# Moving part of the window one-hot work from the vector engine to GpSimd, with the step-phase arena laid out anew and a spacer in the attention gather loop

A Trainium2 kernel in raw Bass, reviewed for correctness before it was run.

## The reference

~~~python
import numpy as np
import jax
import jax.numpy as jnp
def _softmax(x, axis=-1):
    return jax.nn.softmax(x, axis=axis)
def _gelu(x):
    return jax.nn.gelu(x, approximate=True)
def _silu(x):
    return jax.nn.silu(x)
def _sigmoid(x):
    return jax.nn.sigmoid(x)
def _layernorm(x, axis=-1, eps=1e-05):
    m = jnp.mean(x, axis=axis, keepdims=True)
    v = jnp.var(x, axis=axis, keepdims=True)
    return (x - m) / jnp.sqrt(v + eps)
def _scatter_add(tgt, idx, src, axis=0):
    return tgt.at[idx].add(src)
def _segment_sum(src, seg, n):
    return jax.ops.segment_sum(src, seg, n)
kernel_name = 'mk_gnn_resnorm_d2_gnn_r8_3687d6'
def setup_inputs(seed: int=0):
    np.random.seed(seed)
    _w = jnp.asarray
    def _rec_inputs():
        import jax
        import jax.numpy as jnp
        _gk = jax.random.key(seed)
        x = -0.000202 + 1 * jax.random.normal(jax.random.fold_in(_gk, 1), (12500, 64), jnp.float32)
        src = jax.random.randint(jax.random.fold_in(_gk, 2), (200000,), 0, 12500, jnp.int32)
        dst = jnp.minimum((12500 * jax.random.uniform(jax.random.fold_in(_gk, 3), (200000,)) ** 2.0).astype(jnp.int32), 99999)
        _o = jnp.argsort(dst, stable=True)
        src = src[_o]
        dst = dst[_o]
        edge_attr_64 = -8.16379e-05 + 0.999858 * jax.random.normal(jax.random.fold_in(_gk, 12), (200000, 64), jnp.float32)
        edge_weight = jax.random.uniform(jax.random.fold_in(_gk, 14), (200000,), jnp.float32, 0.0, 1)
        return (x, src, dst, edge_attr_64, edge_weight)
    x, src, dst, edge_attr_64, edge_weight = _rec_inputs()
    def _L0_gnn_setup():
        import jax, jax.numpy as jnp
        import numpy as np
        N = 12500
        E = 400000
        D = 64
        K = 10
        ALPHA = 0.1
        key = jax.random.key(seed)
        k1, k2, k3, k4 = jax.random.split(key, 4)
        feat = jax.random.normal(k1, (N, D), dtype=jnp.float32)
        src = jax.random.randint(k2, (E,), 0, N, dtype=jnp.int32)
        dst = jax.random.randint(k3, (E,), 0, N, dtype=jnp.int32)
        edge_weight = jax.random.uniform(k4, (E,), dtype=jnp.float32)
        return {'feat': feat, 'edge_weight': edge_weight, 'src': src, 'dst': dst}
    _L0_gnn_all = _L0_gnn_setup()
    _L0_gnn_in = {k: v for k, v in _L0_gnn_all.items() if k in ()}
    del _L0_gnn_all
    def _L1_gnn_setup():
        import jax, jax.numpy as jnp
        import numpy as np
        N = 12500
        NE = 200000
        IN_DIM = 64
        OUT_DIM = 64
        H = 8
        D = OUT_DIM // H
        key = jax.random.key(seed)
        ks = jax.random.split(key, 12)
        s = 1.0 / np.sqrt(IN_DIM)
        x = jax.random.normal(ks[0], (N, IN_DIM), jnp.float32)
        edge_attr = jax.random.normal(ks[1], (NE, IN_DIM), jnp.float32)
        edge_index = jax.random.randint(ks[2], (2, NE), 0, N, dtype=jnp.int32)
        WQ = jax.random.normal(ks[3], (IN_DIM, OUT_DIM), jnp.float32) * s
        WK = jax.random.normal(ks[4], (IN_DIM, OUT_DIM), jnp.float32) * s
        WE = jax.random.normal(ks[5], (IN_DIM, OUT_DIM), jnp.float32) * s
        WV = jax.random.normal(ks[6], (IN_DIM, OUT_DIM), jnp.float32) * s
        bQ = jax.random.normal(ks[7], (OUT_DIM,), jnp.float32) * 0.01
        bK = jax.random.normal(ks[8], (OUT_DIM,), jnp.float32) * 0.01
        bE = jax.random.normal(ks[9], (OUT_DIM,), jnp.float32) * 0.01
        bV = jax.random.normal(ks[10], (OUT_DIM,), jnp.float32) * 0.01
        return {'x': x, 'edge_attr': edge_attr, 'edge_index': edge_index, 'WQ': WQ, 'bQ': bQ, 'WK': WK, 'bK': bK, 'WE': WE, 'bE': bE, 'WV': WV, 'bV': bV}
    _L1_gnn_all = _L1_gnn_setup()
    _L1_gnn_in = {k: v for k, v in _L1_gnn_all.items() if k in ('WQ', 'bQ', 'WK', 'bK', 'WE', 'bE', 'WV', 'bV')}
    del _L1_gnn_all
    return {'x': x, 'src': src, 'dst': dst, 'edge_attr_64': edge_attr_64, 'edge_weight': edge_weight, 'L1_gnn_WQ': _L1_gnn_in['WQ'], 'L1_gnn_bQ': _L1_gnn_in['bQ'], 'L1_gnn_WK': _L1_gnn_in['WK'], 'L1_gnn_bK': _L1_gnn_in['bK'], 'L1_gnn_WE': _L1_gnn_in['WE'], 'L1_gnn_bE': _L1_gnn_in['bE'], 'L1_gnn_WV': _L1_gnn_in['WV'], 'L1_gnn_bV': _L1_gnn_in['bV']}
def reference(x, src, dst, edge_attr_64, edge_weight, L1_gnn_WQ, L1_gnn_bQ, L1_gnn_WK, L1_gnn_bK, L1_gnn_WE, L1_gnn_bE, L1_gnn_WV, L1_gnn_bV):
    import jax
    import jax.numpy as jnp
    def _L0_gnn_ref(feat, edge_weight, src, dst):
        import jax, jax.numpy as jnp
        import numpy as np
        N = 12500
        E = 400000
        D = 64
        K = 10
        ALPHA = 0.1
        n = feat.shape[0]
        loop = jnp.arange(n, dtype=src.dtype)
        s = jnp.concatenate([src, loop])
        d = jnp.concatenate([dst, loop])
        w = jnp.concatenate([edge_weight, jnp.ones((n,), feat.dtype)])
        deg_out = jax.ops.segment_sum(w, s, num_segments=n)
        deg_in = jax.ops.segment_sum(w, d, num_segments=n)
        inv_sqrt_out = jnp.where(deg_out > 0, jax.lax.rsqrt(deg_out), 0.0)
        inv_sqrt_in = jnp.where(deg_in > 0, jax.lax.rsqrt(deg_in), 0.0)
        wn = w * inv_sqrt_out[s] * inv_sqrt_in[d]
        feat_0 = feat
        def step(h, _):
            agg = jax.ops.segment_sum(h[s] * wn[:, None], d, num_segments=n)
            return ((1.0 - ALPHA) * agg + ALPHA * feat_0, None)
        h, _ = jax.lax.scan(step, feat, None, length=K)
        return h
    def _L1_gnn_ref(x, edge_attr, edge_index, WQ, bQ, WK, bK, WE, bE, WV, bV):
        import jax, jax.numpy as jnp
        import numpy as np
        N = 12500
        NE = 200000
        IN_DIM = 64
        OUT_DIM = 64
        H = 8
        D = OUT_DIM // H
        n = x.shape[0]
        Qh = (x @ WQ + bQ).reshape(n, H, D)
        Kh = (x @ WK + bK).reshape(n, H, D)
        Vh = (x @ WV + bV).reshape(n, H, D)
        Eh = (edge_attr @ WE + bE).reshape(-1, H, D)
        src = edge_index[0]
        dst = edge_index[1]
        inv_sqrt_d = jnp.float32(1.0 / np.sqrt(D))
        score = Kh[src] * Qh[dst] * inv_sqrt_d * Eh
        score = jnp.exp(jnp.clip(score.sum(-1, keepdims=True), -5.0, 5.0))
        msg = Vh[src] * score
        wV = jax.ops.segment_sum(msg, dst, num_segments=n)
        return wV.reshape(n, H * D)
    edge_index = jnp.stack([src, dst])
    x = _layernorm(x + _L0_gnn_ref(x, edge_weight, src, dst), axis=-1)
    x = _layernorm(x + _L1_gnn_ref(x, edge_attr_64, edge_index, L1_gnn_WQ, L1_gnn_bQ, L1_gnn_WK, L1_gnn_bK, L1_gnn_WE, L1_gnn_bE, L1_gnn_WV, L1_gnn_bV), axis=-1)
    return x
_drawn_inputs = setup_inputs
def setup_inputs(seed=0):
    import zlib
    import numpy as np
    out = dict(_drawn_inputs(seed))
    spreads = {}
    factors = {'L1_gnn_bQ': 5.164, 'L1_gnn_bK': 5.367, 'L1_gnn_bE': 4.801}
    for name, (base, spread) in spreads.items():
        noise = np.random.default_rng([zlib.crc32(name.encode()), seed]).standard_normal(out[name].shape)
        drawn = base * np.exp(spread * noise) if base else spread * noise
        out[name] = jnp.asarray(drawn.astype(out[name].dtype))
    for name, factor in factors.items():
        out[name] = (out[name] * factor).astype(out[name].dtype)
    return out
~~~

## The kernel before

This version passed the check below.

Parts that the change does not touch are left out, as marked.

~~~python
import math
from contextlib import ExitStack
import concourse.bass as bass
from concourse import mybir
F32 = mybir.dt.float32
BF16 = mybir.dt.bfloat16
I32 = mybir.dt.int32
U32 = mybir.dt.uint32
ALU = mybir.AluOpType
ACT = mybir.ActivationFunctionType
AX = mybir.AxisListType.X
P = 128
STEPS = 10
ALPHA = 0.1
EPS = 1e-5
HEADS = 8
GT = 4
GE = GT * P
CG = 4
CT = CG * GT
CE = CG * GE
NB = 10
ROUND = 12582912.0
TILES = 1568
PAIRS = TILES // 2
RUN = 8
DENSE_TILES = 980
DENSE_COLS = 5120
GROUP = 1024
TPI = 6
SLOTS = 18
ROWS = 7
DENSE_ITERS = 84
AGG = 16 * P
STREAMS = 4
CHUNKS = 7
LOAD_ROUNDS = 5
HOTS_FROM = 64
HB = 4
FAR = 33
LN_BLOCKS = 14
KVQ_BLOCKS = 7
EDGE_BUFS = 6
KV_BUFS = 4
ARENA = 29696
class Chain:
    def __init__(self, eng, sem, base=0):
        self.eng, self.sem, self.base, self.n = eng, sem, base, 0
    def __call__(self, ins):
        self.n += 1
        ins.then_inc(self.sem, 1)
        self.eng.wait_ge(self.sem, self.base + self.n)
def general(nc, ctx, sem, x, src, dst, edge_attr, edge_weight, WQ, bQ, WK, bK, WE, bE, WV, bV, out):
    N, D = x.shape
    E = src.shape[0]
    DH = D // HEADS
    NJ = -(-N // P // (2 * NB)) * 2 * NB
    NP = N // NJ
    assert NP * NJ == N and NP <= P
    assert NJ % (2 * NB) == 0 and D == 64 and DH * HEADS == D
    NT = P * NJ
    NCH = -(-E // CE)
    assert NCH % 2 == 0
    PAIRS = NCH // 2
    EP = NCH * CE
    NQ = EP // GE
    QB = -(-NQ // P)
    NT_TILES = NQ * GT
    WRAP = 2 * CG
    NODE_PAIRS = NJ // (2 * NB)
    NODE_BLOCKS = 2 * NODE_PAIRS
    ALL_PARTS = [(0, 5), (5, STEPS - 6), (STEPS - 1, 1)]
    assert all(n * PAIRS * 16 * CT < 65536 for _, n in ALL_PARTS)
    ZERO_ROW = EP
    QF = E // GE
    REST = E - QF * GE
    node_rows = nc.dram_tensor("any_node_rows", [NT, D], F32).ap()
    edge_rows = nc.dram_tensor("edge_rows", [EP + P, D], F32).ap()
    same_rows = nc.dram_tensor("same_rows", [(NQ + WRAP) * GE], BF16).ap()
    attr_rows = nc.dram_tensor("attr_rows", [EP, D], F32).ap()
    kv_rows = nc.dram_tensor("any_kv_rows", [NT, 2 * D], F32).ap()
    q_starts = nc.dram_tensor("q_starts", [EP + NT, D], F32).ap()
# ... lines 83 to 88 left out
    def sb(name, shape, dt=F32):
        return ctx.enter_context(nc.sbuf_tensor("any_" + name, shape, dt))
# ... lines 91 to 97 left out
    end_idx = sb("end_idx", [P, NJ + 2 * NB], I32)
    rows_in = sb("rows_in", [P, 2, CT, D])
    scaled = sb("scaled", [P, 2, CT, D])
    sums = sb("sums", [P, 2, CE])
# ... lines 102 to 133 left out
    same_nat = x_sb[:, 0:QB * GE // 2].bitcast(BF16).rearrange("p (r i) -> p r i", i=GE)
    src_pf = rows_in[:, :, :, :].rearrange("p a t f -> p (a t f)")[:, 0:NT_TILES]
    dst_pf = scaled[:, :, :, :].rearrange("p a t f -> p (a t f)")[:, 0:NT_TILES]
    digits = tmp[:, 0:4 * NT_TILES].rearrange("p (a t) -> p a t", a=4)
    src_hi, src_lo, dst_hi, dst_lo = (digits[:, a] for a in range(4))
    HOT = 2 * P + 3 * NJ
    HB = 4
    HOT_ITERS = NT_TILES // (8 * HB)
# ... lines 142 to 150 left out
    x1_ps_all = ctx.enter_context(nc.psum_tensor("any_banks", [P, 8, GE], F32))
# ... lines 152 to 201 left out
    S_ALL = EdgeSems("all", len(ALL_PARTS))
    S_ATT = EdgeSems("att", 1)
# ... lines 204 to 226 left out
    FREE_G = 2 * CG
    FREE_F = 2
    FREE_B = 2
    PG = 2 * CG
# ... lines 231 to 401 left out
    def run_act(act):
# ... lines 403 to 424 left out
        def copy_out(S, q, b, g):
            G = (q * 2 + b) * CG + g
# ... lines 427 to 458 left out
        def attr_copy(q, b, g):
            G = (q * 2 + b) * CG + g
# ... lines 461 to 484 left out
    def run_dve(dve):
# ... lines 486 to 498 left out
        dve.sem_inc(nat_ready, 1)
        v.tensor_tensor(same_nat, dst_f, prev_f, ALU.is_equal).then_inc(same_nat_ready, 1)
        n = 0
        for a, to in ((0, src_pf), (1, dst_pf), (2, w_p[:, 0:NT_TILES])):
# ... lines 503 to 583 left out
        def scan(S, q, b, g, bank):
            G = (q * 2 + b) * CG + g
# ... lines 586 to 663 left out
        def spread_queries(q, b, g):
            G = (q * 2 + b) * CG + g
# ... lines 666 to 674 left out
        EC = 6
# ... lines 676 to 719 left out
    def run_pe(pe):
# ... lines 721 to 754 left out
        def turn_back(S, q, b, g):
            G = (q * 2 + b) * CG + g
# ... lines 757 to 761 left out
        def turn_steps(S, F, parts):
            n_pairs = PAIRS - F
            for k0, n_steps in parts:
                with pe.Fori(0, n_steps) as kk:
                    k = kk + k0
                    def pair(i):
                        q = k * n_pairs + i
                        for b in range(2):
                            for g in range(CG):
                                G = (q * 2 + b) * CG + g
# ... lines 772 to 802 left out
        def project(q, b, g):
            G = (q * 2 + b) * CG + g
# ... lines 805 to 835 left out
def window_starts(E, N, top):
    runs, low = [], 0
    for s in range(0, PAIRS, RUN):
# ... lines 839 to 841 left out
        if first < low:
            first, slope = low, 0
        n = RUN if first + slope * (RUN - 1) <= top else max(0, (top - first) // slope + 1)
        if n:
            runs.append((s, n, first, slope))
        if n < RUN:
            runs.append((s + n, RUN - n, top, 0))
        low = first + slope * (RUN - 1) if n == RUN else top
    return runs
class EarlySems:
# ... lines 852 to 871 left out
def fast(nc, ctx, sem, flag, early, x, src, dst, edge_attr, edge_weight, WQ, bQ, WK, bK, WE, bE, WV, bV, out):
    N, D = x.shape
    E = src.shape[0]
    DH = D // HEADS
    assert D == 64 and DH * HEADS == D
    NB = -(-N // P)
    NT = NB * P
    LAST = N - (NB - 1) * P
    NQ = TILES // 4
    QB = -(-NQ // P)
    QF = E // GE
    REST = E - QF * GE
    FULL = (QB - 1) * P
    assert TILES * P >= E and 0 < REST < GE and QF >= FULL
    RUNS = window_starts(E, N, NT - P)
    BASE = [first + slope * r for _, n, first, slope in RUNS for r in range(n)]
    assert len(BASE) == PAIRS and all(a <= b <= a + P for a, b in zip(BASE, BASE[1:])) and BASE[-1] + P >= NT
    assert BASE[DENSE_TILES // 2 - 1] + P <= DENSE_COLS
    GROUPS = DENSE_COLS // GROUP
    ITERS = (TILES - DENSE_TILES) // TPI
    UNITS = NB * GROUPS
    DENSE_BLOCKS = DENSE_COLS // P
    FIRST_BLOCK = BASE[DENSE_TILES // 2] // P
    LATE = DENSE_BLOCKS - FIRST_BLOCK
    assert ITERS * TPI == TILES - DENSE_TILES and ITERS % 2 == 0 and DENSE_TILES % 2 == 0
    node_rows = [nc.dram_tensor(f"node_rows{h}", [NT, D], F32).ap() for h in range(2)]
    kv_rows = nc.dram_tensor("kv_rows", [NT, 2 * D], F32).ap()
    q_rows = nc.dram_tensor("q_rows", [NT, D], F32).ap()
    key_rows = nc.dram_tensor("key_rows", [TILES * P], F32).ap()
    dense = nc.dram_tensor("dense", [(GROUPS * NT + 1) * GROUP, 1], F32).ap()
    dense_v = dense.rearrange("(r c) o -> r (c o)", c=GROUP)
    def sb(name, shape, dt=F32):
        return ctx.enter_context(nc.sbuf_tensor(name, shape, dt))
    x_sb = sb("x_sb", [P, NB * D])
    u_sb = sb("u_sb", [P, NB * D])
    src_idx = sb("src_idx", [P, TILES], I32)
    w_tab = sb("w_tab", [P, TILES])
    rel = sb("rel", [P, TILES])
    ident = sb("ident", [P, P])
    halves = sb("halves", [P, D])
    iota_f = sb("iota_f", [P, P])
    earlier = sb("earlier", [P, P])
    blank = sb("blank", [P, GROUP])
    ones = sb("ones", [P, P])
    spare = sb("spare", [P, STREAMS])
    inv_out = sb("inv_out", [P, NB])
    inv_in9 = sb("inv_in9", [P, NB])
    out_scale = sb("out_scale", [P, NB])
    w_kvq = sb("w_kvq", [D + 1, 3 * D])
    w_e2 = sb("w_e2", [P, 2 * D])
    e_bias = sb("e_bias", [1, 8 * D])
    bad = sb("bad", [P, 4])
    deg = sb("deg", [P, 2, NB])
    root = sb("root", [P, 2, NB])
    fix = sb("fix", [P, 2, NB])
    arena = sb("arena", [P, ARENA])
    banks = ctx.enter_context(nc.psum_tensor("banks", [P, 8, 512], F32))
    class Carver:
        def __init__(self):
            self.at = 0
        def __call__(self, *shape, dt=F32):
            n = math.prod(shape)
            z = arena[:, self.at:self.at + n]
            self.at += n
            assert self.at <= ARENA
            z = z if dt == F32 else z.bitcast(dt)
            if len(shape) == 1:
                return z
            names = "abcd"[:len(shape)]
            return z.rearrange(f"p ({' '.join(names)}) -> p {' '.join(names)}", **dict(zip(names[1:], shape[1:])))
    carve = Carver()
    base = carve(TILES)
# ... lines 944 to 950 left out
    block_w = carve(TILES, 2)
    key = carve(DENSE_TILES)
    dense_idx = carve(DENSE_TILES, dt=I32)
    add_idx = carve(DENSE_TILES, dt=I32)
    add_w = carve(DENSE_TILES)
    rows1 = carve(2, STREAMS, LOAD_ROUNDS * P)
    repeats = carve(STREAMS)
    keep = carve(STREAMS, dt=I32)
    elsewhere = carve(STREAMS, dt=I32)
    junk = carve(2 * STREAMS, P)
    hot_lo = carve(2, HB, P)
    hot_hi = carve(2, HB, NB)
    hot_hw = carve(2, HB, NB)
    hot_dst = carve(2, HB, P)
    rows0 = u_sb[:, 0:2 * STREAMS * LOAD_ROUNDS * P].rearrange("p (a s e) -> p a s e", a=2, s=STREAMS)
    row_in = [rows0, rows1]
    nat_i = u_sb[:, 0:3 * QB * GE].rearrange("p (a r i) -> p a r i", a=3, i=GE)
    src_nat, dst_nat, w_nat = nat_i[:, 0].bitcast(I32), nat_i[:, 1].bitcast(I32), nat_i[:, 2]
    nat_f = x_sb[:, 0:3 * QB * GE].rearrange("p (a r i) -> p a r i", a=3, i=GE)
    src_nf, dst_nf, key_nf = nat_f[:, 0], nat_f[:, 1], nat_f[:, 2]
    key_ni, low_ni = nat_f[:, 0].bitcast(I32), nat_f[:, 1].bitcast(I32)
    carve = Carver()
    agg = carve(AGG)
    ring = carve(SLOTS, GROUP)
    rows_in = carve(ROWS, TPI, D)
    hot = carve(2, TPI, P)
    dense_sum = carve(GROUPS, 512)
    carry = carve(LATE, D)
    steps_end = carve.at
    carve = Carver()
    carve(AGG)
    kv_in = carve(KV_BUFS, 8, 2 * D)
    attr_in = carve(EDGE_BUFS, 8, D)
    q_in = carve(EDGE_BUFS, 4, D)
    dst_in = carve(EDGE_BUFS, 8 * P, dt=I32)
    dst_end = carve(8 * P, dt=I32)
    edges_end = carve.at
    pick = carve(2, 8 * P)
    put = carve(2, 8, P)
    prod = carve(8, D)
    msg = carve(2, 8, D)
    score = carve(2, 8, HEADS)
    attrT = carve(2, 4 * P)
    base_p = carve(TILES)
# ... lines 995 to 1006 left out
    tail_cleared = sem("tail_cleared")
    x_loaded = sem("x_loaded")
    rows_loaded = [sem("rows_loaded0"), sem("rows_loaded1")]
    rows_done = sem("rows_done")
    summed = sem("summed")
    adds_ready = sem("adds_ready")
    added = [sem(f"added{s}") for s in range(STREAMS)]
    hots_made = sem("hots_made")
    hots_scaled = sem("hots_scaled")
    hots_used = sem("hots_used")
    roots_in = sem("roots_in")
    roots_out = sem("roots_out")
    node_init = sem("node_init")
    unit_loaded = [sem(f"unit_loaded{n}") for n in range(SLOTS)]
    unit_used = sem("unit_used")
    node_stored = sem("node_stored")
    gathered = [sem(f"gathered{n}") for n in range(ROWS)]
    hot_made = sem("hot_made")
    scattered = sem("scattered")
    window_added = sem("window_added")
    window_read = sem("window_read")
    turned = sem("turned")
    sum_copied = sem("sum_copied")
    sum_turned = sem("sum_turned")
    sum_read = sem("sum_read")
    updated = sem("updated")
    step_vec = sem("step_vec")
    ln_vec = sem("ln_vec")
    ln_in = sem("ln_in")
    ln_root = sem("ln_root")
    x1_made = sem("x1_made")
    x1_turned = sem("x1_turned")
    x1_copied = sem("x1_copied")
    kvq_made = sem("kvq_made")
    kvq_copied = sem("kvq_copied")
    kvq_stored = [sem("kvq_stored0"), sem("kvq_stored1")]
    kv_gathered = [sem(f"kv_gathered{n}") for n in range(KV_BUFS)]
# ... lines 1044 to 1062 left out
    def windows(first_pair, n, per):
        win, off = [], []
        for i in range(n):
            b = BASE[first_pair + i * per:first_pair + (i + 1) * per]
            win.append((b[0], min(b[-1] + P, NT) - b[0]))
            off.append([z - b[0] for z in b])
            assert b[-1] + P - b[0] <= 256
        return win, off
    def finished(win, first_block):
        done, b = [[] for _ in win], first_block
        for i in range(len(win)):
            upto = win[i + 1][0] if i + 1 < len(win) else NT
            while b < NB and (b + 1) * P <= upto:
                done[i].append(b)
# ... lines 1077 to 1080 left out
    WIN, OFF = windows(DENSE_TILES // 2, ITERS, TPI // 2)
    DONE = finished(WIN, FIRST_BLOCK)
    ATT = TILES // 8
    A_WIN, A_OFF = windows(0, ATT, 4)
    A_DONE = finished(A_WIN, 0)
    GROUP_AT = {DENSE_ITERS + 2 * g: g for g in range(GROUPS)}
    UNIT_AT = [n * DENSE_ITERS // UNITS for n in range(UNITS)]
    BLOCK_AT = [(i + DENSE_BLOCKS) % NB for i in range(NB)]
    UPDATES = []
# ... lines 1090 to 1097 left out
    UPDATED_AT = {}
    for n, (kind, i, what) in enumerate(UPDATES):
        for b in (what if kind == "tail" else range(what * 8, what * 8 + 8)):
            UPDATED_AT[b] = n
            last_use = max(UNIT_AT[m] for m in range(UNITS) if BLOCK_AT[m // GROUPS] == b)
            assert last_use <= i - (kind == "dense")
    assert len(UPDATED_AT) == NB
    ROUNDS = DENSE_TILES // STREAMS
    CHUNK = ROUNDS // CHUNKS
    assert CHUNK * CHUNKS == ROUNDS and CHUNK % LOAD_ROUNDS == 0
    LOADS = ROUNDS // LOAD_ROUNDS
    HOT_BATCHES = TILES // HB
# ... lines 1110 to 1112 left out
    def att_buf(a):
        return dst_end if a == ATT - 1 else dst_in[:, a % EDGE_BUFS, :]
    def flag_sp(sp):
        sp.wait_ge(pads_set, 1)
        for a, nat in ((dst, dst_nat), (src, src_nat), (edge_weight, w_nat)):
            done = w_loaded if a is edge_weight else nat_loaded
            sp.dma_start(nat[:, 0:QB - 1, :], a[0:FULL * GE].rearrange("(r p i) -> p r i", p=P, i=GE)).then_inc(done, 16)
            sp.dma_start(nat[0:QF - FULL, QB - 1, :], a[FULL * GE:QF * GE].rearrange("(p i) -> p i", i=GE)).then_inc(done, 16)
            sp.dma_start(nat[QF - FULL:QF - FULL + 1, QB - 1, 0:REST], a[QF * GE:E].rearrange("(p i) -> p i", p=1)).then_inc(done, 16)
    def run_sp(sp):
# ... lines 1123 to 1152 left out
        for k in range(STEPS):
            for m in range(UNITS):
                n = k * UNITS + m
                j, g = BLOCK_AT[m // GROUPS], m % GROUPS
                if n >= SLOTS:
                    sp.wait_ge(unit_used, n + 1 - SLOTS)
                at = 1 + g * NT + j * P
                sp.dma_start(ring[:, n % SLOTS, :], dense_v[at:at + P, :]).then_inc(unit_loaded[n % SLOTS], 16)
        for n in range(NB // KVQ_BLOCKS):
            sp.wait_ge(kvq_copied, n + 1)
# ... lines 1163 to 1195 left out
    def flag_pool(pool):
        pool.memset(ident[:, :], 0.0)
        pool.memset(halves[:, :], 0.0)
        pool.memset(earlier[:, :], 1.0)
        pool.iota(iota_f[:, :], pattern=[[1, P]], base=0, channel_multiplier=0, allow_small_or_imprecise_dtypes=True)
        pool.iota(spare[:, :], pattern=[[P, STREAMS]], base=0, channel_multiplier=1, allow_small_or_imprecise_dtypes=True)
        pool.memset(ones[:, :], 1.0).then_inc(consts, 1)
# ... lines 1203 to 1213 left out
    def run_pool(pool):
        gp = nc.gpsimd
        for r in range(ROUNDS):
            c = r // CHUNK
            if r % CHUNK == 0:
                top = BASE[min((c + 1) * CHUNK * STREAMS, DENSE_TILES) // 2 - 1] + P - 1
                for g in range(top // GROUP + 1):
                    pool.wait_ge(dense_cleared[g], 32 if g == 0 else 16)
                if r:
                    for s in range(STREAMS):
                        pool.wait_ge(added[s], 16 * r)
            pool.wait_ge(adds_ready, r + 1)
            for s, t in enumerate(round_tiles(r)):
                if r % CHUNK:
                    pool.wait_ge(added[s], 16 * r)
                gp.indirect_dma_start(out=dense, out_offset=bass.IndirectOffsetOnAxis(ap=add_idx[:, t:t + 1].bitcast(U32), axis=0),
                                     in_=add_w[:, t:t + 1], in_offset=None, compute_op=ALU.add).then_inc(added[s], 16)
        for k in range(STEPS):
            pool.wait_ge(node_stored, 16 * (1 + k * len(UPDATES)))
            for i in range(ITERS):
                n = k * ITERS + i
                if n >= ROWS:
                    pool.wait_ge(scattered, n + 1 - ROWS)
                for s in range(TPI):
                    t = DENSE_TILES + i * TPI + s
                    gp.indirect_dma_start(out=rows_in[:, n % ROWS, s, :], out_offset=None, in_=node_rows[k % 2],
                                         in_offset=bass.IndirectOffsetOnAxis(ap=src_idx[:, t:t + 1].bitcast(U32), axis=0)).then_inc(gathered[n % ROWS], 16)
        pool.wait_ge(steps_done, 1)
        base_v = base_p.rearrange("p (r u) -> p r u", u=2)
        for at, n, first, slope in RUNS:
            last = pool.iota(base_v[:, at:at + n, :], pattern=[[slope, n], [0, 2]], base=first, channel_multiplier=1, allow_small_or_imprecise_dtypes=True)
        last.then_inc(att_tables, 1)
        for b in range(2):
            pool.wait_ge(kvq_stored[b], 16 * (NB // KVQ_BLOCKS))
        for a in range(ATT):
            if a >= KV_BUFS:
                pool.wait_ge(msg_made, a + 1 - KV_BUFS)
            for s in range(8):
                t = a * 8 + s
                gp.indirect_dma_start(out=kv_in[:, a % KV_BUFS, s, :], out_offset=None, in_=kv_rows,
                                     in_offset=bass.IndirectOffsetOnAxis(ap=src_idx[:, t:t + 1].bitcast(U32), axis=0)).then_inc(kv_gathered[a % KV_BUFS], 16)
    def flag_act(act):
        act.wait_ge(blank_set, 1)
        act.dma_start(dense_v[0:1, :], blank[0:1, :]).then_inc(dense_cleared[0], 16)
        for g in range(GROUPS):
            at = 1 + g * NT
            act.dma_start(dense_v[at:at + NT, :].rearrange("(j p) c -> p j c", p=P), blank[:, :].unsqueeze(1).broadcast_to([P, NB, GROUP])).then_inc(dense_cleared[g], 16)
    def run_act(act):
        for n in range(HOT_BATCHES):
            act.wait_ge(hots_made, n + 1)
            if n >= 2:
                act.wait_ge(hots_used, n - 1)
            for t in range(HB):
                col = n * HB + t
                last = nc.scalar.activation(hot_hw[:, n % 2, t, :], hot_hi[:, n % 2, t, :], ACT.Copy, scale=w_tab[:, col:col + 1])
            last.then_inc(hots_scaled, 1)
        act.wait_ge(roots_in, 1)
        nc.scalar.activation(root[:, :, :], deg[:, :, :], ACT.Sqrt).then_inc(roots_out, 1)
        act.wait_ge(node_init, 1)
        act.dma_start(node_rows[0].rearrange("(j p) f -> p j f", p=P), u_sb[:, :].rearrange("p (j f) -> p j f", f=D)).then_inc(node_stored, 16)
        for k in range(STEPS):
# ... lines 1275 to 1278 left out
            for n, (kind, i, what) in enumerate(UPDATES):
# ... lines 1280 to 1286 left out
                act.wait_ge(updated, k * len(UPDATES) + n + 1)
                j0, m = (what * 8, 8) if kind == "dense" else (what[0], len(what))
                act.dma_start(to[j0 * P:(j0 + m) * P, :].rearrange("(j p) f -> p j f", p=P), u_sb[:, j0 * D:(j0 + m) * D].rearrange("p (j f) -> p j f", f=D)).then_inc(node_stored, 16)
        kvq_at = 0
# ... lines 1291 to 1303 left out
        for a in range(ATT + 3):
            if a < ATT:
                act.wait_ge(clipped, a + 1)
                nc.scalar.activation(score[:, a % 2, :, :], score[:, a % 2, :, :], ACT.Exp).then_inc(exp_made, 1)
                if a + 2 < ATT:
                    copy_attr(a + 2)
            for c in Y_AFTER[a - 1] if a else []:
                act.wait_ge(ln_in, NB // LN_BLOCKS + c + 1)
                nc.scalar.activation(stat[:, 0, :], stat[:, 1, :], ACT.Sqrt).then_inc(ln_root, 1)
# ... lines 1313 to 1327 left out
    Y_AFTER = [[] for _ in range(ATT + 2)]
# ... lines 1329 to 1336 left out
    def flag_dve(dve):
# ... lines 1338 to 1345 left out
        v.tensor_copy(src_nf, src_nat).then_inc(nat_floats, 1)
        for n, to in enumerate((dst_f, src_f, w_tab[:, :])):
            to_v = to.rearrange("p (q u) -> p u q", u=4)
            for r in range(QB):
# ... lines 1350 to 1355 left out
        v.memset(bad[:, :], 0.0)
        link(v.tensor_tensor(rel[:, :], dst_f, base, ALU.subtract))
        half, edge = E // P, E % P
        v.memset(rel[:, half + 1:TILES], 0.0)
# ... lines 1360 to 1374 left out
    def run_dve(dve, linked):
# ... lines 1376 to 1378 left out
        v.tensor_copy(src_idx[:, :], src_f)
        d = slice(0, DENSE_TILES)
        link(v.memset(junk, 0.0))
        link(v.tensor_scalar(tmp_i[:, d], dst_i[:, d], GROUP.bit_length() - 1, None, ALU.logical_shift_right))
# ... lines 1383 to 1409 left out
        link(v.tensor_tensor(dst_f, dst_f, src_f, ALU.subtract))
        link(v.tensor_tensor(block_w[:, :, 1], dst_f, w_tab[:, :], ALU.mult))
        link(v.tensor_tensor(block_w[:, :, 0], w_tab[:, :], block_w[:, :, 1], ALU.subtract))
        def hots(n):
            if n >= 2:
                dve.wait_ge(hots_used, n - 1)
            at = slice(n * HB, (n + 1) * HB)
            def is_digit(to, digit, size):
                return v.tensor_tensor(to, iota_f[:, 0:size].unsqueeze(1).broadcast_to([P, HB, size]), digit[:, at].unsqueeze(2).broadcast_to([P, HB, size]), ALU.is_equal)
            is_digit(hot_hi[:, n % 2], src_hi, NB)
            is_digit(hot_lo[:, n % 2], src_lo, P)
            is_digit(hot_dst[:, n % 2], dst_lo, P).then_inc(hots_made, 1)
        made = 0
        for rnd in range(ROUNDS):
# ... lines 1424 to 1429 left out
            for s, t in enumerate(round_tiles(rnd)):
                v.scalar_tensor_tensor(junk[:, s, :], rows[:, 0, s, e], key[:, t:t + 1], rows[:, 1, s, e], ALU.is_equal, ALU.mult, accum_out=add_w[:, t:t + 1])
                last = v.scalar_tensor_tensor(junk[:, STREAMS + s, :], rows[:, 0, s, e], key[:, t:t + 1], earlier[:, :], ALU.is_equal, ALU.mult, accum_out=repeats[:, s:s + 1])
            last.then_inc(rows_done, 1)
            dve.wait_ge(rows_done, rnd + 1)
# ... lines 1435 to 1456 left out
        fin(v.tensor_scalar(deg[:, :, :], deg[:, :, :], 1e-30, None, ALU.max))
        dve.sem_inc(roots_in, 1)
        dve.wait_ge(roots_out, 1)
        fin(v.reciprocal(root[:, :, :], root[:, :, :]))
        fin(v.tensor_tensor(fix[:, :, :], root[:, :, :], root[:, :, :], ALU.mult))
        fin(v.tensor_tensor(fix[:, :, :], fix[:, :, :], deg[:, :, :], ALU.mult))
        fin(v.tensor_scalar(fix[:, :, :], fix[:, :, :], -0.5, 1.5, ALU.mult, ALU.add))
        fin(v.tensor_tensor(root[:, :, :], root[:, :, :], fix[:, :, :], ALU.mult))
        v.tensor_tensor(inv_in9[:, :], inv_in9[:, :], root[:, 1, :], ALU.mult)
        fin(v.tensor_tensor(inv_out[:, :], inv_out[:, :], root[:, 0, :], ALU.mult))
        dve.wait_ge(x_loaded, 32)
        v.tensor_copy(out_scale[:, :], inv_out[:, :])
        v.tensor_copy(banks[:, 7, 0:P], iota_f[:, :])
        fin(v.tensor_tensor(by_node(u_sb, 0, NB), by_node(x_sb, 0, NB), spread(inv_out[:, :], NB), ALU.mult))
        dve.sem_inc(node_init, 1)
        iota_ps = banks[:, 7, 0:P]
        def hot_windows(n):
            k, i = divmod(n, ITERS)
            for s in range(TPI):
                t = DENSE_TILES + i * TPI + s
                last = v.tensor_scalar(hot[:, n % 2, s, :], iota_ps, rel[:, t:t + 1], w_tab[:, t:t + 1], ALU.is_equal, ALU.mult)
            last.then_inc(hot_made, 1)
        def add_window(k, i):
            n = k * ITERS + i
            win = banks[:, 5 + i % 2, :]
            first, size = WIN[i]
            old = WIN[i - 1][0] + WIN[i - 1][1] if i else first
            dve.wait_ge(scattered, n + 1)
            if n:
                dve.wait_ge(window_added, n)
            if i == 0 and first % P:
                for o, at, m in pieces(first - first % P, first, AGG):
                    v.memset(agg[:, at:at + m], 0.0)
            for o, at, m in pieces(first, old, AGG):
                last = v.tensor_tensor(agg[:, at:at + m], win[:, o:o + m], agg[:, at:at + m], ALU.add)
            for o, at, m in pieces(old, first + size, AGG):
                last = v.tensor_copy(agg[:, at:at + m], win[:, old - first + o:old - first + o + m])
            last.then_inc(window_added, 1)
        step = Chain(dve, step_vec, fin.n)
# ... lines 1496 to 1504 left out
        for k in range(STEPS):
            if k == STEPS - 1:
                v.memset(out_scale[:, :], 1.0)
            for i in range(ITERS + 2):
# ... lines 1509 to 1513 left out
                if i < ITERS:
                    add_window(k, i)
                done = DONE[i - 2] if i >= 2 else []
                if done:
                    dve.wait_ge(turned, sum(1 for z in DONE if z) * k + sum(1 for z in DONE[:i - 1] if z))
# ... lines 1519 to 1567 left out
        for b in range(2):
            dve.wait_ge(kvq_stored[b], 16 * (NB // KVQ_BLOCKS))
        norm(v.tensor_copy(iota_ps, iota_f[:, :]))
        def picks(a):
            dve.wait_ge(win_loaded[a % EDGE_BUFS], 80 * (a // EDGE_BUFS + 1))
# ... lines 1573 to 1575 left out
            t = slice(a * 8, a * 8 + 8)
            v.tensor_tensor(pick[:, a % 2, :].rearrange("p (t e) -> p t e", e=P), att_buf(a).rearrange("p (t e) -> p t e", e=P), base_p[:, t].unsqueeze(2).broadcast_to([P, 8, P]), ALU.is_equal).then_inc(pick_made, 1)
            v.tensor_tensor(put[:, a % 2, :, :], iota_ps.unsqueeze(1).broadcast_to([P, 8, P]), rel[:, t].unsqueeze(2).broadcast_to([P, 8, P]), ALU.is_equal).then_inc(pick_made, 1)
        edge = Chain(dve, att_vec)
        def scores(a):
# ... lines 1581 to 1651 left out
    def run_pe(pe):
        mm = nc.tensor.matmul
        pe.wait_ge(consts, 5)
        mm(banks[:, 4, 0:NB], blank[:, 0:P], blank[:, 0:NB], start=True, stop=False, skip_group_check=True)
        mm(banks[:, 5, 0:NB + 2], blank[:, 0:P], blank[:, 0:NB + 2], start=True, stop=False, skip_group_check=True)
        for n in range(HOT_BATCHES):
            pe.wait_ge(hots_scaled, n + 1)
            for t in range(HB):
                col = n * HB + t
                b0 = BASE[col // 2] // P
                end = col == TILES - 1
                mm(banks[:, 4, 0:NB], hot_lo[:, n % 2, t, :], hot_hw[:, n % 2, t, :], start=False, stop=end, skip_group_check=True)
                last = mm(banks[:, 5, b0:b0 + 2], hot_dst[:, n % 2, t, :], block_w[:, col, :], start=False, stop=end, skip_group_check=True)
            last.then_inc(hots_used, 1)
        asked = [0]
# ... lines 1667 to 1676 left out
        for k in range(STEPS):
            m = 0
            turns = 0
            for i in range(ITERS + 2):
                n = k * ITERS + i
                while m < UNITS and UNIT_AT[m] == i:
# ... lines 1683 to 1685 left out
                    if k and m < GROUPS:
                        pe.wait_ge(sum_read, (k - 1) * GROUPS + g + 1)
                    pe.wait_ge(unit_loaded[u % SLOTS], 16 * (u // SLOTS + 1))
                    for h in range(2):
                        last = mm(banks[h * D:(h + 1) * D, g, :], u_sb[:, j * D:(j + 1) * D], ring[:, u % SLOTS, h * 512:(h + 1) * 512],
                                  start=m < GROUPS, stop=m >= UNITS - GROUPS, tile_position=(0, h * D), skip_group_check=True)
                    last.then_inc(unit_used, 1)
                    m += 1
                free = k * (ITERS + 2) + i - 1
                if free > 0:
                    pe.wait_ge(window_read, free)
                win = banks[:, 5 + i % 2, :]
                if i >= 2 and DONE[i - 2]:
                    pe.wait_ge(window_added, k * ITERS + i - 1)
                    for c, b in enumerate(DONE[i - 2]):
                        at = b * P % AGG
                        last = mm(win[:, 256 + c * D:256 + (c + 1) * D], agg[:, at:at + P], halves[:, :], start=True, stop=True, skip_group_check=True)
                    last.then_inc(turned, 1)
                if i < ITERS:
                    pe.wait_ge(hot_made, n + 1)
                    pe.wait_ge(gathered[n % ROWS], 16 * TPI * (n // ROWS + 1))
                    for s in range(TPI):
                        h, o = s % 2, OFF[i][s // 2]
                        last = mm(win[h * D:(h + 1) * D, o:o + P], rows_in[:, n % ROWS, s, :], hot[:, n % 2, s, :],
                                  start=s < 2, stop=s >= TPI - 2, tile_position=(0, h * D), skip_group_check=True)
                    last.then_inc(scattered, 1)
                if i in GROUP_AT:
                    g = GROUP_AT[i]
                    pe.wait_ge(sum_copied, k * GROUPS + g + 1)
                    for c in range(4):
                        last = nc.tensor.transpose(banks[:, g, :].rearrange("p (h c f) -> p c h f", h=2, c=4)[:, c], dense_sum[:, g, c * P:(c + 1) * P], ident[:, :])
                    last.then_inc(sum_turned, 1)
        pe.wait_ge(tables, 16 * 16)
        pe.wait_ge(ones_row, 1)
        for n in range(NB // KVQ_BLOCKS):
            at = 2 * (n % 2)
            pe.wait_ge(x1_made, n * KVQ_BLOCKS // LN_BLOCKS + 1)
            if n >= 2:
                pe.wait_ge(x1_copied, n - 1)
            for c in range(KVQ_BLOCKS):
                j = n * KVQ_BLOCKS + c
                last = nc.tensor.transpose(banks[0:D, at + c // 4, c % 4 * P:(c % 4 + 1) * P], x_sb[:, j * D:(j + 1) * D], ident[:, :])
# ... lines 1728 to 1731 left out
            for c in range(KVQ_BLOCKS):
                last = mm(banks[:, 4 + c // 2, c % 2 * 3 * D:(c % 2 + 1) * 3 * D], x1T[0:D + 1, n % 2, c * P:(c + 1) * P], w_kvq[:, :], start=True, stop=True)
            last.then_inc(kvq_made, 1)
        pe.wait_ge(kvq_copied, NB // KVQ_BLOCKS)
        def turn_attr(a):
            pe.wait_ge(attr_loaded[a % EDGE_BUFS], 16 * (a // EDGE_BUFS + 1) + (16 if a == ATT - 1 else 0))
            if a:
                pe.wait_ge(attr_copied, a)
# ... lines 1740 to 1742 left out
        def project(a):
            q_ps, e_ps = banks[:, a % 2, :], banks[:, 2 + a % 2, :]
            pe.wait_ge(attr_copied, a + 1)
            if a >= 2:
                pe.wait_ge(clipped, a - 1)
            mm(e_ps, ones[0:1, :], e_bias[0:1, :], start=True, stop=False, skip_group_check=True)
            for r in range(4):
                mm(e_ps[:, r * P:(r + 1) * P], attrT[:, a % 2, r * P:(r + 1) * P], w_e2[:, :], start=False, stop=True, skip_group_check=True)
            pe.wait_ge(pick_made, 2 * a + 2)
            for s in range(8):
                last = mm(q_ps[:, s * D:(s + 1) * D], pick[:, a % 2, s * P:(s + 1) * P], q_in[:, a % EDGE_BUFS, s // 2, :], start=True, stop=True, skip_group_check=True)
            last.then_inc(qe_made, 1)
        turn_attr(0)
        turn_attr(1)
        project(0)
        for a in range(ATT + 2):
# ... lines 1759 to 1762 left out
            if a >= 2:
                pe.wait_ge(att_read, a - 1)
            win = banks[:, 5 + a % 2, :]
            last = None
            for c, b in enumerate(A_DONE[a - 2] if a >= 2 else []):
                if c == 0:
                    pe.wait_ge(att_added, a - 1)
                at = b * P % AGG
                last = mm(win[:, 256 + c * D:256 + (c + 1) * D], agg[:, at:at + P], halves[:, :], start=True, stop=True, skip_group_check=True)
            if a < ATT:
                pe.wait_ge(msg_made, a + 1)
                for s in range(8):
                    h, o = s % 2, A_OFF[a][s // 2]
                    last = mm(win[h * D:(h + 1) * D, o:o + P], msg[:, a % 2, s, :], put[:, a % 2, s, :],
                              start=s < 2, stop=s >= 6, tile_position=(0, h * D), skip_group_check=True)
            if last is None:
                pe.sem_inc(att_scattered, 1)
            else:
                last.then_inc(att_scattered, 1)
    return (flag_sp, flag_pool, flag_act, flag_dve, flag_pe), (run_sp, run_pool, run_act, run_dve, run_pe)
def build(nc, x, src, dst, edge_attr, edge_weight, WQ, bQ, WK, bK, WE, bE, WV, bV, out):
    args = (x, src, dst, edge_attr, edge_weight, WQ, bQ, WK, bK, WE, bE, WV, bV, out)
    with ExitStack() as ctx:
        def sem(name):
            return ctx.enter_context(nc.semaphore(name))
        flag = ctx.enter_context(nc.sbuf_tensor("flag", [1, 1], I32))
        early = EarlySems(sem)
        with ExitStack() as way:
            any_sp, any_pool, any_act, any_dve, any_pe = general(nc, way, lambda name: way.enter_context(nc.semaphore("any_" + name)), *args)
        with ExitStack() as way:
            (flag_sp, flag_pool, flag_act, flag_dve, flag_pe), (run_sp, run_pool, run_act, run_dve, run_pe) = fast(
                nc, way, lambda name: way.enter_context(nc.semaphore(name)), flag, early, *args)
        block = ctx.enter_context(nc.Block())
        def all_early(eng):
            eng.wait_ge(early.consts, 5)
            for g, cleared in enumerate(early.dense_cleared):
                eng.wait_ge(cleared, 32 if g == 0 else 16)
        def choose(eng):
            way = eng.alloc_register(f"way_{eng.engine.name}")
# ... lines 1802 to 1849 left out
_INS = ['x', 'src', 'dst', 'edge_attr_64', 'edge_weight', 'L1_gnn_WQ', 'L1_gnn_bQ', 'L1_gnn_WK', 'L1_gnn_bK',
        'L1_gnn_WE', 'L1_gnn_bE', 'L1_gnn_WV', 'L1_gnn_bV']
_OUTS = [((12500, 64), 'float32')]
def kernel(**inputs):
# ... lines 1854 to 1859 left out
    for name in _INS:
        a = _np.ascontiguousarray(inputs[name])
        arrays[f"in_{name}_dram"] = a
        args.append(nc.dram_tensor(f"in_{name}_dram", a.shape, _mybir.dt.from_np(a.dtype), kind="ExternalInput").ap())
    for i, (shape, dtype) in enumerate(_OUTS):
        dt = _mybir.dt.from_np(_np.dtype(dtype))
        args.append(nc.dram_tensor(f"out_{i}_dram", shape, dt, kind="ExternalOutput").ap())
# ... lines 1867 to 1871 left out
~~~

## The change

Two of the six weighted one-hot matrices that each sparse window needs are now built by GpSimd with `pool.tensor_scalar`, into a seven-deep buffer that follows the gather slots. The vector engine builds only four, which takes load off the engine that paces each propagation step. One dense ring slot is given up. In the attention phase a short `memset` of a private buffer spaces the batches of K/V gathers.

~~~diff
--- before.py
+++ after.py
@@ -27,11 +27,13 @@
 DENSE_TILES = 980
 DENSE_COLS = 5120
 GROUP = 1024
 TPI = 6
-SLOTS = 18
+SLOTS = 17
 ROWS = 7
 DENSE_ITERS = 84
+POOL_HOTS = 2
+SPACER = 768
 AGG = 16 * P
 STREAMS = 4
 CHUNKS = 7
 LOAD_ROUNDS = 5
@@ -921,8 +923,9 @@
     w_e2 = sb("w_e2", [P, 2 * D])
     e_bias = sb("e_bias", [1, 8 * D])
     bad = sb("bad", [P, 4])
     deg = sb("deg", [P, 2, NB])
+    spacer = sb("spacer", [P, SPACER])
     root = sb("root", [P, 2, NB])
     fix = sb("fix", [P, 2, NB])
     arena = sb("arena", [P, ARENA])
     banks = ctx.enter_context(nc.psum_tensor("banks", [P, 8, 512], F32))
@@ -972,9 +975,10 @@
     carve = Carver()
     agg = carve(AGG)
     ring = carve(SLOTS, GROUP)
     rows_in = carve(ROWS, TPI, D)
-    hot = carve(2, TPI, P)
+    hot = carve(2, TPI - POOL_HOTS, P)
+    pool_hot = carve(ROWS, POOL_HOTS, P)
     dense_sum = carve(GROUPS, 512)
     carry = carve(LATE, D)
     steps_end = carve.at
     carve = Carver()
@@ -1021,8 +1025,9 @@
     unit_used = sem("unit_used")
     node_stored = sem("node_stored")
     gathered = [sem(f"gathered{n}") for n in range(ROWS)]
     hot_made = sem("hot_made")
+    pool_hot_made = sem("pool_hot_made")
     scattered = sem("scattered")
     window_added = sem("window_added")
     window_read = sem("window_read")
     turned = sem("turned")
@@ -1237,8 +1242,12 @@
                 for s in range(TPI):
                     t = DENSE_TILES + i * TPI + s
                     gp.indirect_dma_start(out=rows_in[:, n % ROWS, s, :], out_offset=None, in_=node_rows[k % 2],
                                          in_offset=bass.IndirectOffsetOnAxis(ap=src_idx[:, t:t + 1].bitcast(U32), axis=0)).then_inc(gathered[n % ROWS], 16)
+                for c in range(POOL_HOTS):
+                    t = DENSE_TILES + (i + 1) * TPI - POOL_HOTS + c
+                    last = pool.tensor_scalar(pool_hot[:, n % ROWS, c, :], iota_f[:, :], rel[:, t:t + 1], w_tab[:, t:t + 1], ALU.is_equal, ALU.mult)
+                last.then_inc(pool_hot_made, 1)
         pool.wait_ge(steps_done, 1)
         base_v = base_p.rearrange("p (r u) -> p r u", u=2)
         for at, n, first, slope in RUNS:
             last = pool.iota(base_v[:, at:at + n, :], pattern=[[slope, n], [0, 2]], base=first, channel_multiplier=1, allow_small_or_imprecise_dtypes=True)
@@ -1251,8 +1260,9 @@
             for s in range(8):
                 t = a * 8 + s
                 gp.indirect_dma_start(out=kv_in[:, a % KV_BUFS, s, :], out_offset=None, in_=kv_rows,
                                      in_offset=bass.IndirectOffsetOnAxis(ap=src_idx[:, t:t + 1].bitcast(U32), axis=0)).then_inc(kv_gathered[a % KV_BUFS], 16)
+            pool.memset(spacer[:, :], 0.0)
     def flag_act(act):
         act.wait_ge(blank_set, 1)
         act.dma_start(dense_v[0:1, :], blank[0:1, :]).then_inc(dense_cleared[0], 16)
         for g in range(GROUPS):
@@ -1471,9 +1481,9 @@
         dve.sem_inc(node_init, 1)
         iota_ps = banks[:, 7, 0:P]
         def hot_windows(n):
             k, i = divmod(n, ITERS)
-            for s in range(TPI):
+            for s in range(TPI - POOL_HOTS):
                 t = DENSE_TILES + i * TPI + s
                 last = v.tensor_scalar(hot[:, n % 2, s, :], iota_ps, rel[:, t:t + 1], w_tab[:, t:t + 1], ALU.is_equal, ALU.mult)
             last.then_inc(hot_made, 1)
         def add_window(k, i):
@@ -1703,11 +1713,13 @@
                     last.then_inc(turned, 1)
                 if i < ITERS:
                     pe.wait_ge(hot_made, n + 1)
                     pe.wait_ge(gathered[n % ROWS], 16 * TPI * (n // ROWS + 1))
+                    pe.wait_ge(pool_hot_made, n + 1)
                     for s in range(TPI):
                         h, o = s % 2, OFF[i][s // 2]
-                        last = mm(win[h * D:(h + 1) * D, o:o + P], rows_in[:, n % ROWS, s, :], hot[:, n % 2, s, :],
+                        c = s - (TPI - POOL_HOTS)
+                        last = mm(win[h * D:(h + 1) * D, o:o + P], rows_in[:, n % ROWS, s, :], hot[:, n % 2, s, :] if c < 0 else pool_hot[:, n % ROWS, c, :],
                                   start=s < 2, stop=s >= TPI - 2, tile_position=(0, h * D), skip_group_check=True)
                     last.then_inc(scattered, 1)
                 if i in GROUP_AT:
                     g = GROUP_AT[i]
~~~

## The check

The check is the build for the chip, then a run in the instruction-level simulator with its race detector on. The run must end, and the outputs must be finite and agree with the reference within bounds. The ways it can end:

A. it passes
B. a data race: two accesses to the same memory (SBUF, PSUM or DRAM) that nothing orders, a PSUM bank conflict among them
C. a semaphore race: a wait that different increments can meet, or an increment or clear that is not ordered with a wait and can change what the wait sees
D. deadlock or hang: instructions wait on each other for ever, whether the build finds the cycle, the simulator stops, or the run times out
E. NaN or inf turns up in an output or on the way
F. wrong values: finite, but they differ from the reference by more than the check allows
G. a read of memory that was never written or still holds another tile's data, or an access out of bounds
H. the build refuses the kernel: no space, an operand or instruction that the hardware rules do not allow, or a check of the builder such as low-precision accumulation
I. the chip stops the program with an error

## The review, before the run

**New one-hot buffer.** GpSimd writes `pool_hot[:, n % ROWS, c, :]` and PE reads it. Reuse is guarded by `pool.wait_ge(scattered, n + 1 - ROWS)` at the head of trip n, so PE has finished trip n-7. The read is guarded by `pe.wait_ge(pool_hot_made, n + 1)`. There is one increment per trip, on the second of two in-order instructions. Over 10 × 98 trips, increments and waits both reach 980. Safe.

**Indices.** Pool uses `t = DENSE_TILES + (i + 1) * TPI - POOL_HOTS + c`, that is i·6+4+c. PE uses `c = s - 4`, so s = 4, 5 take `pool_hot` and s = 0..3 take `hot`. The split is complete and free of overlap.

**Inputs of the Pool instruction.** `rel` and `w_tab` are finished by DVE before `node_init`. ACT waits on that before the store that raises `node_stored`, and Pool waits on `node_stored`. `iota_f` is an early constant. The values equal DVE's PSUM copy, so the numerics are unchanged.

**Deadlock.** Pool needs `scattered` from seven trips earlier and, at the head of each step, `node_stored`. SP needs `unit_used` from 17 units earlier, and a trip uses at most six units. No cycle.

**Space.** The step carve is 2048 + 17408 + 2688 + 1024 + 1792 + 2560 = 27520, plus `carry`. `FIRST_BLOCK` should be about 37 or 38, so `carry` is about 192 columns, inside 29696. The visible SBUF tensors sum to about 204 KB per partition with `spacer`, under the roughly 208 KiB usable. Semaphores: one added, one `unit_loaded` removed.

**Spacer.** Successive `pool.memset(spacer[:, :], 0.0)` write the same bytes with no wait on Pool's own completion. Nothing reads them and Pool runs in order. A strict detector could still object to the write after write. The earlier code gives every `junk` write in a round its own slot, so this is not wholly closed.

**Arena aliasing, the least trusted place.** Dropping a slot moves `rows_in` from column 20480 to 19456. The first-phase tables underneath did not move.

Seven lines are hidden between `base` and `block_w`. Seven table names are used without a visible definition: `dst_f`, `src_f`, `dst_i`, `tmp_i`, `src_hi`, `src_lo`, `dst_lo`. If each is `carve(TILES)`, then `block_w` starts at 12544, `key` at 15680, `dense_idx` at 16660, `add_idx` at 17640, and `add_w` spans 18620 to 19600. The whole phase then ends at 29372, which fits the arena; an eighth full table would not.

Before the change, `add_w` lay wholly under the ring. SP has to wait for all of `added` before it loads ring slots, because those loads read `dense`.

Now `add_w[:, 836:980]` lies under `rows_in[:, 0, 0..2, :]`. Pool's gathers for n = 0 write there after only `pool.wait_ge(node_stored, 16 * (1 + k * len(UPDATES)))`.

The scatters read `in_=add_w[:, t:t + 1]`. Each round waits only for earlier rounds (`pool.wait_ge(added[s], 16 * r)`), and nothing on Pool waits for round 244. That last round should include tile 979, at column 19599. The chain DVE → `node_init` → ACT → `node_stored` shows no wait on `added`. A hidden SP line that waits on `added` before loading x would order it.

The Trainium skill, in "DMA: Bandwidth & Descriptors", gives the completion semaphore as the ordering that a kernel has between DMAs. In practice the scatter ends long before, so values would be right, but a detector that follows semaphores could report a write against a read that no semaphore orders.

**Other shifted areas.** `pool_hot` (23168–24960) covers the tail of `rows1`, `repeats`, `keep`, `elsewhere` and some of `junk`, which DVE is done with before `node_init`. `base_p` overlaps the tail of `pool_hot`, but is written after `steps_done`. The edge buffers end at 17920, still under the ring.

Chances: A 0.37, B 0.48, C 0.02, D 0.02, E 0.01, F 0.02, G 0.02, H 0.05, I 0.01.

Forecast: B

## The result

The version failed with a data race.

~~~text
RaceCondition: Single-core race (core 0)
WRITE(spacer) without proper synchronization with prior op WRITE(spacer) which is Pool instruction #9042, but this WRITE is only synchronized with Pool instructions through #8934.
Prior Instruction I-37183 :  PL Memset out=[dt.float32@spacer_set:[[768, 128], [1, 768]]] mode=Const constant=0 
Current Instruction I-37208 :  PL Memset out=[dt.float32@spacer_set:[[768, 128], [1, 768]]] mode=Const constant=0 
~~~

## The repair

A later version passed the same check. Against the failing version:

~~~diff
--- before.py
+++ after.py
@@ -1056,18 +1056,19 @@
     exp_made = sem("exp_made")
     msg_made = sem("msg_made")
     att_scattered = sem("att_scattered")
     att_added = sem("att_added")
     att_read = sem("att_read")
     att_vec = sem("att_vec")
     att_tables = sem("att_tables")
     att_cleared = sem("att_cleared")
     steps_done = sem("steps_done")
+    spaced = sem("spaced")
     ones_row = sem("ones_row_x1")
     y_made = sem("y_made")
     y_stored = sem("y_stored")
     def windows(first_pair, n, per):
         win, off = [], []
         for i in range(n):
             b = BASE[first_pair + i * per:first_pair + (i + 1) * per]
             win.append((b[0], min(b[-1] + P, NT) - b[0]))
             off.append([z - b[0] for z in b])
@@ -1255,19 +1256,21 @@
         for b in range(2):
             pool.wait_ge(kvq_stored[b], 16 * (NB // KVQ_BLOCKS))
         for a in range(ATT):
             if a >= KV_BUFS:
                 pool.wait_ge(msg_made, a + 1 - KV_BUFS)
             for s in range(8):
                 t = a * 8 + s
                 gp.indirect_dma_start(out=kv_in[:, a % KV_BUFS, s, :], out_offset=None, in_=kv_rows,
                                      in_offset=bass.IndirectOffsetOnAxis(ap=src_idx[:, t:t + 1].bitcast(U32), axis=0)).then_inc(kv_gathered[a % KV_BUFS], 16)
-            pool.memset(spacer[:, :], 0.0)
+            if a:
+                pool.wait_ge(spaced, a)
+            pool.memset(spacer[:, :], 0.0).then_inc(spaced, 1)
     def flag_act(act):
         act.wait_ge(blank_set, 1)
         act.dma_start(dense_v[0:1, :], blank[0:1, :]).then_inc(dense_cleared[0], 16)
         for g in range(GROUPS):
             at = 1 + g * NT
             act.dma_start(dense_v[at:at + NT, :].rearrange("(j p) c -> p j c", p=P), blank[:, :].unsqueeze(1).broadcast_to([P, NB, GROUP])).then_inc(dense_cleared[g], 16)
     def run_act(act):
         for n in range(HOT_BATCHES):
             act.wait_ge(hots_made, n + 1)
~~~

## Which parts matter

Each of these was run through the same check:

- only the part of the repair at lines 1065 to 1065 (from `ones_row = sem("ones_row_x1")`) of the failing version: failed with a data race, as before

## Why

The fault is the new last line of the attention gather loop: `pool.memset(spacer[:, :], 0.0)`. Every trip of `for a in range(ATT)` writes the same `[P, SPACER]` tensor, all 768 columns on all 128 partitions. `ATT = TILES // 8` is 1568 / 8 = 196, so there are 196 writes of the same bytes. The memset carries no `then_inc`, and no wait stands between one memset and the next that refers to the earlier one.

The tool's message is that case. Prior and current instruction are both `PL Memset` on `spacer_set` with the same pattern and constant 0. The prior one is Pool instruction #9042, and what the current one has waited for covers Pool only through #8934. The detector does not accept program order on Pool as proof that the earlier write has finished. It wants an explicit drain of Pool, or a wait that leads back to a semaphore that the earlier write, or a later Pool compute instruction, raised on completion.

Nothing in the loop can supply one. Apart from the wait, the only other Pool instructions there are the eight gathers. Their increments go to `kv_gathered` and report the landing of DMA data, not the completion of a Pool memset. From trip 4 on, `pool.wait_ge(msg_made, a + 1 - KV_BUFS)` waits on a semaphore that, by its name and this use, the consumers of the gathered rows raise (that code is left out). No completion of a memset can be in that chain, since no memset signals one, and trips 1 to 3 lack even that wait. The last Pool compute instruction in the code above that signals completion is `last.then_inc(att_tables, 1)`, ahead of the loop. So the detector's knowledge of Pool's progress stays behind the first memset whichever trip is looked at.

The repair has two parts. `spaced = sem("spaced")` declares a semaphore. In the loop, `.then_inc(spaced, 1)` makes each memset report completion, and `if a: pool.wait_ge(spaced, a)` holds the next one back. Before the memset of trip a, exactly a memsets (trips 0 to a-1) have been issued, each adding 1, so the value a is reached only when all have finished. Trip 0 has nothing to wait for. The wait cannot block for ever, since the memsets it needs stand earlier on the same engine and wait on nothing later.

This is a real ordering and not a way round the check: the second write now starts after the first is done. The run of parts fits. The part at line 1065, where the semaphore is declared, failed on its own with a data race as before, so the lines in the loop are what removes it. They need the declaration in order to name the semaphore. Leaving out the spacer memset altogether should also remove the report; not run.

The rest of the change has no part in the failure. `pool_hot`, `POOL_HOTS`, the `pool_hot_made` semaphore, the 17-slot ring and the moved arena offsets are the same in the later version that passed. That includes the overlap of `add_w` with `rows_in`, if the carve lines left out above do place `add_w` there. The passing run shows that the check does not object to this layout; the lines that order the two, if any, are left out as well.

The numbers in the message leave two things open. The instruction numbers alone do not say which two trips the two memsets belong to, because the length of `RUNS` and the tool's way of counting Pool instructions are not shown, though trips 0 and 1 are the first pair that nothing orders. Nor do they say which wait brought Pool's known progress to #8934.

## On a chip

Only the checker should object: both writes put 0.0 into the same bytes, and no line shown reads `spacer`. The Trainium skill's "GPSIMD Engine Reference" says that consecutive Pool instructions are no barrier between the Q7 cores, but that each core serves the same 16 partitions of every instruction and finishes its share of one before the next; so even an overlap in time would leave zeros. This rests on that page and the code; nothing was run on a chip.

## The review in hindsight

The letter was right, but the main argument pointed at another place. The review did find the faulty line: it said that the memsets "write the same bytes with no wait on Pool's own completion" and that a strict detector could object. It then discounted this with "Nothing reads them and Pool runs in order" and gave its least trust to the arena overlap of `add_w` and `rows_in`.

The step that went wrong was to let program order on one engine, and the absence of a reader, weigh against a write after write. Whether the detector accepts program order was left open. The code points to the answer, though on another engine and partly for reads after writes: class `Chain` exists so that an engine waits on its own increments, and `add_window` has DVE wait on its own `window_added` before it touches `agg` again. `run_dve` waits on its own `rows_done` as well. The review itself noticed that `junk` writes get separate slots. Against that pattern, a bare memset in a 196-trip loop stands out: neither it nor any later Pool compute instruction in the loop signals completion.

The `add_w` suspicion was stated as depending on lines not printed, and it gave no report: the run failed on `spacer`, and the later version kept the same arena layout and passed.

The checks of the `pool_hot` counts, the tile indices, the arena size and deadlock agree with the passing version, which keeps all of them.

## What to carry to other kernels

When a kernel with hand-written semaphores gains a Pool instruction in a loop, even a dummy one for timing, check every later trip's write to the same bytes for a completion wait on the earlier one or an explicit drain. In this check, program order on one engine did not order two writes, and equal constants with no reader did not excuse them. A write without a completion increment, with no later instruction of the engine's own that signals completion, leaves nothing to wait on, and here the completion of DMAs issued after it from the same queue did not stand in; give it an increment and a wait counted by trip.
